# A small crossbar DMA transpose of the input added to the sync engine's opening loads, with its own SBUF tile and semaphore

A Trainium2 kernel in raw Bass, reviewed for correctness before it was run.

## The reference

~~~python
import numpy as np
import jax
import jax.numpy as jnp
def _softmax(x, axis=-1):
    return jax.nn.softmax(x, axis=axis)
def _gelu(x):
    return jax.nn.gelu(x, approximate=True)
def _silu(x):
    return jax.nn.silu(x)
def _sigmoid(x):
    return jax.nn.sigmoid(x)
def _layernorm(x, axis=-1, eps=1e-05):
    m = jnp.mean(x, axis=axis, keepdims=True)
    v = jnp.var(x, axis=axis, keepdims=True)
    return (x - m) / jnp.sqrt(v + eps)
def _scatter_add(tgt, idx, src, axis=0):
    return tgt.at[idx].add(src)
def _segment_sum(src, seg, n):
    return jax.ops.segment_sum(src, seg, n)
kernel_name = 'mk_adaln_attn_ffn_d1_seqx_r8_38d985'
def setup_inputs(seed: int=0):
    np.random.seed(seed)
    _w = jnp.asarray
    def _rec_inputs():
        import jax
        import jax.numpy as jnp
        _rk = jax.random.key(seed)
        x = -7.109e-05 + 0.9999 * jax.random.normal(jax.random.fold_in(_rk, 1), (128, 32, 512), jnp.float32)
        _lenS = 32 - jax.random.randint(jax.random.fold_in(_rk, 7), (128,), 0, max(1, 32 // 4) + 1, jnp.int32)
        _lenS2 = 32 - jax.random.randint(jax.random.fold_in(_rk, 8), (128,), 0, max(1, 32 // 4) + 1, jnp.int32)
        itok_B_0_15 = jax.random.randint(jax.random.fold_in(_rk, 11), (128,), 0, 16, jnp.int32)
        itok_B_3_7 = jax.random.randint(jax.random.fold_in(_rk, 12), (128,), 3, 8, jnp.int32)
        return (x, itok_B_0_15, itok_B_3_7)
    x, itok_B_0_15, itok_B_3_7 = _rec_inputs()
    def _L0_cond_setup():
        import jax, jax.numpy as jnp
        import numpy as np
        B, C, T = (64, 32, 512)
        S, D = (16, 32)
        key = jax.random.key(seed)
        k1, k2, k3 = jax.random.split(key, 3)
        x = jax.random.normal(k1, (B, C, T), dtype=jnp.float32)
        condition = jax.random.randint(k2, (B,), 0, S, dtype=jnp.int64)
        bound = float(np.sqrt(6.0 / C))
        weights = jax.random.uniform(k3, (S, C, D), dtype=jnp.float32, minval=-bound, maxval=bound)
        return {'x': x, 'condition': condition, 'weights': weights}
    _L0_cond_all = _L0_cond_setup()
    _L0_cond_in = {k: v for k, v in _L0_cond_all.items() if k in ('weights',)}
    del _L0_cond_all
    def _L0_attn_setup():
        import jax, jax.numpy as jnp
        import numpy as np
        import math
        D_MODEL = 512
        N_HEADS = 32
        HEAD_DIM = D_MODEL // N_HEADS
        CLIP_QKV = 8.0
        ALIBI_BIAS_MAX = 8
        LN_EPS = 1e-05
        def _alibi_slopes(total_num_heads: int, alibi_bias_max: int) -> jnp.ndarray:
            next_p2 = 2 ** math.ceil(math.log2(total_num_heads))
            m = jnp.arange(1, next_p2 + 1, dtype=jnp.float32) * (alibi_bias_max / next_p2)
            slopes = 1.0 / jnp.power(2.0, m)
            if next_p2 != total_num_heads:
                slopes = jnp.concatenate([slopes[1::2], slopes[::2]])[:total_num_heads]
            return slopes
        def _layer_norm(x, w, b):
            mu = jnp.mean(x, axis=-1, keepdims=True)
            var = jnp.var(x, axis=-1, keepdims=True)
            return (x - mu) * jax.lax.rsqrt(var + LN_EPS) * w + b
        key = jax.random.key(seed)
        k0, k1, k2 = jax.random.split(key, 3)
        B, S = (2, 256)
        return {'hidden_states': jax.random.normal(k0, (B, S, D_MODEL), dtype=jnp.float32), 'w_qkv': jax.random.normal(k1, (3 * D_MODEL, D_MODEL), dtype=jnp.float32) * 0.02, 'q_ln_w': jnp.ones((D_MODEL,), jnp.float32), 'q_ln_b': jnp.zeros((D_MODEL,), jnp.float32), 'k_ln_w': jnp.ones((D_MODEL,), jnp.float32), 'k_ln_b': jnp.zeros((D_MODEL,), jnp.float32), 'w_out': jax.random.normal(k2, (D_MODEL, D_MODEL), dtype=jnp.float32) * 0.02}
    _L0_attn_all = _L0_attn_setup()
    _L0_attn_in = {k: v for k, v in _L0_attn_all.items() if k in ('w_qkv', 'q_ln_w', 'q_ln_b', 'k_ln_w', 'k_ln_b', 'w_out')}
    del _L0_attn_all
    def _L0_cond2_setup():
        import jax, jax.numpy as jnp
        import numpy as np
        MAX_LORAS, OUT, IN = (8, 512, 512)
        B, S = (4, 256)
        key = jax.random.key(seed)
        k1, k2, k3 = jax.random.split(key, 3)
        x = jax.random.normal(k1, (B, S, IN), dtype=jnp.float32)
        weight = jax.random.normal(k2, (MAX_LORAS, OUT, IN), dtype=jnp.float32) * 0.02
        adapter_ids = jax.random.randint(k3, (B,), 0, MAX_LORAS, dtype=jnp.int32)
        return {'x': x, 'weight': weight, 'adapter_ids': adapter_ids}
    _L0_cond2_all = _L0_cond2_setup()
    _L0_cond2_in = {k: v for k, v in _L0_cond2_all.items() if k in ('weight',)}
    del _L0_cond2_all
    def _L0_ffn_setup():
        import jax, jax.numpy as jnp
        import numpy as np
        HID, INT, LAT, NE, K = (512, 1024, 256, 8, 2)
        LN_EPS = 1e-05
        def _layernorm(x, gamma, beta):
            mu = jnp.mean(x, axis=-1, keepdims=True)
            var = jnp.var(x, axis=-1, keepdims=True)
            return (x - mu) * jax.lax.rsqrt(var + LN_EPS) * gamma + beta
        key = jax.random.key(seed)
        ks = jax.random.split(key, 8)
        s = lambda d: 1.0 / np.sqrt(d)
        return {'hidden_states': jax.random.normal(ks[0], (4, 256, HID), jnp.float32), 'gate_w': jax.random.normal(ks[1], (HID, NE), jnp.float32) * s(HID), 'up_w': jax.random.normal(ks[2], (HID, INT), jnp.float32) * s(HID), 'down_w': jax.random.normal(ks[3], (INT, HID), jnp.float32) * s(INT), 'fc1_w': jax.random.normal(ks[4], (HID, LAT), jnp.float32) * s(HID), 'fc2_w': jax.random.normal(ks[5], (LAT, HID), jnp.float32) * s(LAT), 'expert_w': jax.random.normal(ks[6], (LAT, LAT), jnp.float32), 'ln_gamma': jnp.ones((HID,), jnp.float32), 'ln_beta': jnp.zeros((HID,), jnp.float32)}
    _L0_ffn_all = _L0_ffn_setup()
    _L0_ffn_in = {k: v for k, v in _L0_ffn_all.items() if k in ('gate_w', 'up_w', 'down_w', 'fc1_w', 'fc2_w', 'expert_w', 'ln_gamma', 'ln_beta')}
    del _L0_ffn_all
    return {'x': x, 'itok_B_0_15': itok_B_0_15, 'itok_B_3_7': itok_B_3_7, 'L0_cond_weights': _L0_cond_in['weights'], 'L0_attn_w_qkv': _L0_attn_in['w_qkv'], 'L0_attn_q_ln_w': _L0_attn_in['q_ln_w'], 'L0_attn_q_ln_b': _L0_attn_in['q_ln_b'], 'L0_attn_k_ln_w': _L0_attn_in['k_ln_w'], 'L0_attn_k_ln_b': _L0_attn_in['k_ln_b'], 'L0_attn_w_out': _L0_attn_in['w_out'], 'L0_cond2_weight': _L0_cond2_in['weight'], 'L0_ffn_gate_w': _L0_ffn_in['gate_w'], 'L0_ffn_up_w': _L0_ffn_in['up_w'], 'L0_ffn_down_w': _L0_ffn_in['down_w'], 'L0_ffn_fc1_w': _L0_ffn_in['fc1_w'], 'L0_ffn_fc2_w': _L0_ffn_in['fc2_w'], 'L0_ffn_expert_w': _L0_ffn_in['expert_w'], 'L0_ffn_ln_gamma': _L0_ffn_in['ln_gamma'], 'L0_ffn_ln_beta': _L0_ffn_in['ln_beta']}
def reference(x, itok_B_0_15, itok_B_3_7, L0_cond_weights, L0_attn_w_qkv, L0_attn_q_ln_w, L0_attn_q_ln_b, L0_attn_k_ln_w, L0_attn_k_ln_b, L0_attn_w_out, L0_cond2_weight, L0_ffn_gate_w, L0_ffn_up_w, L0_ffn_down_w, L0_ffn_fc1_w, L0_ffn_fc2_w, L0_ffn_expert_w, L0_ffn_ln_gamma, L0_ffn_ln_beta):
    import jax
    import jax.numpy as jnp
    def _L0_cond_ref(x, condition, weights):
        import jax, jax.numpy as jnp
        import numpy as np
        B, C, T = (64, 32, 512)
        S, D = (16, 32)
        W = weights[condition]
        return jnp.einsum('bct,bcd->bdt', x, W)
    def _L0_attn_ref(hidden_states, w_qkv, q_ln_w, q_ln_b, k_ln_w, k_ln_b, w_out):
        import jax, jax.numpy as jnp
        import numpy as np
        import math
        D_MODEL = 512
        N_HEADS = 32
        HEAD_DIM = D_MODEL // N_HEADS
        CLIP_QKV = 8.0
        ALIBI_BIAS_MAX = 8
        LN_EPS = 1e-05
        def _alibi_slopes(total_num_heads: int, alibi_bias_max: int) -> jnp.ndarray:
            next_p2 = 2 ** math.ceil(math.log2(total_num_heads))
            m = jnp.arange(1, next_p2 + 1, dtype=jnp.float32) * (alibi_bias_max / next_p2)
            slopes = 1.0 / jnp.power(2.0, m)
            if next_p2 != total_num_heads:
                slopes = jnp.concatenate([slopes[1::2], slopes[::2]])[:total_num_heads]
            return slopes
        def _layer_norm(x, w, b):
            mu = jnp.mean(x, axis=-1, keepdims=True)
            var = jnp.var(x, axis=-1, keepdims=True)
            return (x - mu) * jax.lax.rsqrt(var + LN_EPS) * w + b
        B, S, D = hidden_states.shape
        qkv = jnp.einsum('bsd,ed->bse', hidden_states, w_qkv)
        qkv = jnp.clip(qkv, -CLIP_QKV, CLIP_QKV)
        q, k, v = jnp.split(qkv, 3, axis=-1)
        q = _layer_norm(q, q_ln_w, q_ln_b)
        k = _layer_norm(k, k_ln_w, k_ln_b)
        q = q.reshape(B, S, N_HEADS, HEAD_DIM)
        k = k.reshape(B, S, N_HEADS, HEAD_DIM)
        v = v.reshape(B, S, N_HEADS, HEAD_DIM)
        scale = HEAD_DIM ** (-0.5)
        scores = jnp.einsum('bqhd,bkhd->bhqk', q, k) * scale
        pos = jnp.arange(S)
        rel = pos[None, :] - pos[:, None]
        slopes = _alibi_slopes(N_HEADS, ALIBI_BIAS_MAX)
        bias = slopes[:, None, None] * rel.astype(jnp.float32)
        causal = rel <= 0
        scores = jnp.where(causal[None, None], scores + bias[None], -jnp.inf)
        probs = jax.nn.softmax(scores, axis=-1)
        attn = jnp.einsum('bhqk,bkhd->bqhd', probs, v).reshape(B, S, D)
        return jnp.einsum('bsd,ed->bse', attn, w_out)
    def _L0_cond2_ref(x, weight, adapter_ids):
        import jax, jax.numpy as jnp
        import numpy as np
        MAX_LORAS, OUT, IN = (8, 512, 512)
        B, S = (4, 256)
        w = weight[adapter_ids]
        return jnp.einsum('bsi,boi->bso', x, w)
    def _L0_ffn_ref(hidden_states, gate_w, up_w, down_w, fc1_w, fc2_w, expert_w, ln_gamma, ln_beta):
        import jax, jax.numpy as jnp
        import numpy as np
        HID, INT, LAT, NE, K = (512, 1024, 256, 8, 2)
        LN_EPS = 1e-05
        def _layernorm(x, gamma, beta):
            mu = jnp.mean(x, axis=-1, keepdims=True)
            var = jnp.var(x, axis=-1, keepdims=True)
            return (x - mu) * jax.lax.rsqrt(var + LN_EPS) * gamma + beta
        logits = jnp.einsum('bsh,he->bse', hidden_states, gate_w)
        routing_weights, selected_experts = jax.lax.top_k(logits, K)
        h = jax.nn.relu(jnp.einsum('bsh,hi->bsi', hidden_states, up_w)) ** 2
        shared_out = jnp.einsum('bsi,ih->bsh', h, down_w)
        x_latent = jnp.einsum('bsh,hl->bsl', hidden_states, fc1_w)
        expert_out = jnp.einsum('bsl,lm->bsm', x_latent, expert_w)
        moe_out = expert_out * jnp.sum(routing_weights, axis=-1, keepdims=True)
        routed_out = jnp.einsum('bsl,lh->bsh', moe_out, fc2_w)
        return _layernorm(shared_out + routed_out, ln_gamma, ln_beta)
    x = x + _L0_attn_ref(_L0_cond_ref(x, itok_B_0_15, L0_cond_weights), L0_attn_w_qkv, L0_attn_q_ln_w, L0_attn_q_ln_b, L0_attn_k_ln_w, L0_attn_k_ln_b, L0_attn_w_out)
    x = x + _L0_ffn_ref(_L0_cond2_ref(x, L0_cond2_weight, itok_B_3_7), L0_ffn_gate_w, L0_ffn_up_w, L0_ffn_down_w, L0_ffn_fc1_w, L0_ffn_fc2_w, L0_ffn_expert_w, L0_ffn_ln_gamma, L0_ffn_ln_beta)
    return x
_drawn_inputs = setup_inputs
def setup_inputs(seed=0):
    import zlib
    import numpy as np
    out = dict(_drawn_inputs(seed))
    spreads = {'L0_attn_q_ln_w': (1.0, 0.6),
     'L0_attn_q_ln_b': (0.0, 0.548),
     'L0_attn_k_ln_w': (1.0, 0.574),
     'L0_attn_k_ln_b': (0.0, 0.8),
     'L0_ffn_ln_gamma': (1.0, 0.2),
     'L0_ffn_ln_beta': (0.0, 0.1)}
    factors = {}
    for name, (base, spread) in spreads.items():
        noise = np.random.default_rng([zlib.crc32(name.encode()), seed]).standard_normal(out[name].shape)
        drawn = base * np.exp(spread * noise) if base else spread * noise
        out[name] = jnp.asarray(drawn.astype(out[name].dtype))
    for name, factor in factors.items():
        out[name] = (out[name] * factor).astype(out[name].dtype)
    return out
~~~

## The kernel before

This version passed the check below.

Parts that the change does not touch are left out, as marked.

~~~python
from contextlib import ExitStack
import numpy as np
import concourse.bass as bass
from concourse import mybir
F32 = mybir.dt.float32
F32R = mybir.dt.float32r
BF16 = mybir.dt.bfloat16
I32 = mybir.dt.int32
ALU = mybir.AluOpType
ACT = mybir.ActivationFunctionType
AX = mybir.AxisListType
P = 128
BATCHES, SEQ, DM = 128, 32, 512
TOKENS = BATCHES * SEQ
BPT = P // SEQ
TILES = TOKENS // P
KC = DM // P
HEADS, HD = 32, 16
HPC = P // HD
HG = HEADS // BPT
ROWS = 2
HPR = HPC // ROWS
RP = P // ROWS
VD = HD + 1
VW = BPT * VD
STYLES = 16
ADAPTERS = 8
SLOTS = (BATCHES + ADAPTERS * (BPT - 1)) // BPT
INNER = 1024
FC = INNER // P
LAT = 256
LC = LAT // P
EXPERTS = 8
GROUP = 4
GROUPS = TILES // GROUP
UP_CHUNKS = KC * INNER // DM
ROUTE_CHUNKS = KC
CHUNKS = UP_CHUNKS + ROUTE_CHUNKS + FC
CLIP = 8.0
SCALE = HD ** -0.5
EPS = 1e-5
MASKED = -1e30
ABSENT = 2.0 ** 17
C_BIAS = 0
C_IDENT = C_BIAS + HEADS * SEQ
C_WMASK = C_IDENT + P
C_ROW = C_WMASK + P
C_SLOT = C_ROW + P
C_VAL = C_SLOT + SLOTS * BPT
C_COL = C_VAL + SEQ
C_PMOD = C_COL + 1
C_POW = C_PMOD + 1
C_SIZE = C_POW + 2
def head_order():
    n = np.arange(HEADS).reshape(KC, ROWS, HPR)
    return n.transpose(1, 0, 2).reshape(-1)
def feature_order():
    c, r, d, h = np.meshgrid(np.arange(KC), np.arange(ROWS), np.arange(HD), np.arange(HPR), indexing="ij")
    return ((c * HPC + r * HPR + h) * HD + d).reshape(-1)
def constants():
    p = np.arange(P)
    q = p % SEQ
    c = np.zeros((P, C_SIZE), np.float32)
    m = np.arange(1, HEADS + 1, dtype=np.float32) * np.float32(8 / HEADS)
    slopes = (np.float32(1.0) / np.power(np.float32(2.0), m)).astype(np.float32)
    rel = (np.arange(SEQ)[None, :] - q[:, None]).astype(np.float32)
    bias = slopes[head_order()][None, :, None] * rel[:, None, :]
    c[:, C_BIAS:C_IDENT] = np.where(rel[:, None, :] <= 0, bias, np.float32(MASKED)).reshape(P, -1)
    c[:, C_IDENT:C_WMASK] = np.eye(P)
    own = p[:, None] // SEQ == np.arange(BPT)[None, :]
    c[:, C_WMASK:C_ROW] = np.repeat(own, SEQ, axis=1)
    c[:, C_ROW:C_SLOT] = p[None, :]
    c[:, C_SLOT:C_VAL] = np.arange(SLOTS * BPT)[None, :]
    c[:, C_VAL:C_COL] = (SEQ * p - ABSENT)[:, None]
    c[:, C_COL] = p
    c[:, C_PMOD] = q
    c[:, C_POW:C_POW + 2] = -0.5
    return c
def program(nc, x, style_ids, adapter_ids, style_w, wqkv, wo, qk_ln, w2, w_up, w_down, fc1t, expert,
            fc2, gate, ffn_ln, consts, out):
    x1_rows = nc.dram_tensor("x1_rows", [TOKENS, DM], F32, kind="Internal").ap()
    y_rows = nc.dram_tensor("y_rows", [TOKENS, DM], F32, kind="Internal").ap()
    route_rows = nc.dram_tensor("route_rows", [P, KC, DM], F32, kind="Internal").ap()
    ffn_parts = [nc.dram_tensor(f"ffn_{n}", [CHUNKS, P, DM], F32, kind="Internal").ap() for n in ("high", "low")]
    top = ExitStack()
    def tiles_in(stack):
        def sb(name, shape, dt=F32):
            return stack.enter_context(nc.sbuf_tensor(name, shape, dt))
        return sb
    sb = tiles_in(top)
    def psum(name, shape, dt=F32):
        return top.enter_context(nc.psum_tensor(name, shape, dt))
    def sem(name):
        return top.enter_context(nc.semaphore(name))
    cst = sb("cst", [P, C_SIZE])
    ident = cst[:, C_IDENT:C_WMASK]
    bias = cst[:, C_BIAS:C_IDENT].rearrange("p (h k) -> p h k", h=HEADS)
    qkln = sb("qkln", [P, 4 * KC])
    slot_rows = sb("slot_rows", [P, SLOTS], I32)
    slot_adapter = sb("slot_adapter", [1, SLOTS], I32)
    bank = [psum(f"bank{i}", [P, DM]) for i in range(2, 8)]
    pair = psum("pair", [P, 2, DM])
    B2, B3, B4, B5, B6, B7 = (b[:, :] for b in bank)
    tile_rows = sb("tile_rows", [P, TILES], I32)
    style_idx = sb("style_idx", [P, TILES], I32)
    gate_raw = sb("gate_raw", [P, KC, EXPERTS])
    gate_hl = sb("gate_hl", [P, KC, 2, EXPERTS], F32R)
    early = ExitStack()
    esb = tiles_in(early)
    fc1_sb = esb("fc1_sb", [P, LC, DM])
    fc2_sb = esb("fc2_sb", [P, LC, DM])
    latT = esb("latT", [P, LC, DM])
    ex_sb = esb("ex_sb", [P, LC, LAT])
    early.close()
    loaded = ExitStack()
    w2t = tiles_in(loaded)("w2t", [P, KC, DM])
    loaded.close()
    w2_lo = sb("w2_lo", [P, KC, DM], F32R)
    w2_hi = sb("w2_hi", [P, KC, DM], F32R)
    xgT_hi = sb("xgT_hi", [P, DM], F32R)
    xgT_lo = sb("xgT_lo", [P, DM], F32R)
    xg = [sb(f"xg{i}", [P, DM]) for i in range(2)]
    ys = [sb(f"ys{i}", [P, DM]) for i in range(2)]
    XR, VR = 8, 5
    att = ExitStack()
    asb = tiles_in(att)
    wqkv_hi = asb("wqkv_hi", [P, 3, KC, DM], F32R)
    wqkv_lo = asb("wqkv_lo", [P, 3, KC, DM], F32R)
    h_hi = [asb(f"h_hi{i}", [P, KC, P], F32R) for i in range(2)]
    h_lo = [asb(f"h_lo{i}", [P, KC, P], F32R) for i in range(2)]
    xt = [asb(f"xt{i}", [P, DM]) for i in range(4)]
    qn = [asb(f"qn{i}", [P, DM]) for i in range(2)]
    kn = [asb(f"kn{i}", [P, DM]) for i in range(2)]
    style_rows = [asb(f"style_rows{i}", [P, SEQ]) for i in range(XR)]
    style_bd = [asb(f"style_bd{i}", [P, BPT, SEQ]) for i in range(2)]
    vf = [asb(f"vf{i}", [P, DM]) for i in range(2)]
    q_hi = asb("q_hi", [P, KC, P], BF16)
    q_lo = asb("q_lo", [P, KC, P], BF16)
    wo_hi = asb("wo_hi", [P, BPT, DM], F32R)
    wo_lo = asb("wo_lo", [P, BPT, DM], F32R)
    v_hl = [asb(f"v_hl{i}", [P, 2, HEADS, VD], BF16) for i in range(VR)]
    prep = ExitStack()
    psb = tiles_in(prep)
    stage = [psb(f"stage{i}", [P, KC, DM]) for i in range(4)]
    ids_row = psb("ids_row", [P, BATCHES], I32)
    ids_col = psb("ids_col", [P, 1], I32)
    style_col = psb("style_col", [P, 1], I32)
    idr = psb("idr", [P, BATCHES])
    idc = psb("idc", [P, 1])
    stylec = psb("stylec", [P, 1])
    keyr = psb("keyr", [P, BATCHES])
    keyc = psb("keyc", [P, 1])
    before = psb("before", [P, BATCHES])
    after = psb("after", [P, BATCHES])
    same = psb("same", [P, BATCHES])
    rank = psb("rank", [P, 1])
    sorted_row = psb("sorted_row", [P, 1])
    at_rank = psb("at_rank", [P, BATCHES])
    style_of = psb("style_of", [P, SEQ])
    row_of = psb("row_of", [P, SEQ])
    within = psb("within", [P, 1])
    within_i = psb("within_i", [P, 1], I32)
    place_i = psb("place_i", [P, 1], I32)
    place = psb("place", [P, 1])
    first = psb("first", [P, 1])
    earlier = psb("earlier", [P, 1])
    slot_no = psb("slot_no", [P, 1])
    column = psb("column", [P, 1])
    onehot = psb("onehot", [P, SLOTS * BPT])
    scaled = psb("scaled", [P, TILES])
    table_f = [psb(f"table_f{i}", [P, SLOTS]) for i in range(4)]
    prep.close()
    k_hl = asb("k_hl", [P, 2, KC * P], BF16)
    probsT = asb("probsT", [P, HEADS * SEQ])
    kx = asb("kx", [P, HPR, 2, KC * P], BF16)
    probs = asb("probs", [P, HEADS, SEQ])
    xt += [asb(f"xt{i}", [P, DM]) for i in (4, 5)]
    vx = asb("vx", [P, BPT, 2, HEADS, VD], BF16)
    p_hi = asb("p_hi", [P, HEADS * SEQ], BF16)
    p_lo = asb("p_lo", [P, HEADS * SEQ], BF16)
    xt.append(asb("xt6", [P, DM]))
    stats = [asb(f"stats{i}", [P, 2, 6]) for i in range(2)]
    mean_var = [asb(f"mean_var{i}", [P, 2, 2]) for i in range(2)]
    var_eps = [asb(f"var_eps{i}", [P, 2]) for i in range(2)]
    neg_mean = [asb(f"neg_mean{i}", [P, 2]) for i in range(2)]
    rstd = [asb(f"rstd{i}", [P, 2]) for i in range(2)]
    shift = [asb(f"shift{i}", [P, 2]) for i in range(2)]
    row_max = asb("row_max", [P, HEADS])
    recip = asb("recip", [P, 2, 4, BPT])
    on = asb("on", [P, BPT, HG, HD])
    o_hi = asb("o_hi", [P, BPT, P], F32R)
    o_lo = asb("o_lo", [P, BPT, P], F32R)
    xt.append(asb("xt7", [P, DM]))
    x1t = [asb(f"x1t{i}", [P, DM]) for i in range(2)]
    att.close()
    TOK = GROUP * P
    u_hi, u_lo = [None] * FC, [None] * FC
    def u_tiles(chunks, parts=("u_hi", "u_lo")):
        for f in chunks:
            for n in parts:
                {"u_hi": u_hi, "u_lo": u_lo}[n][f] = sb(f"{n}{f}", [P, TOK], F32R)
    up_hi = sb("up_hi", [P, UP_CHUNKS, DM], F32R)
    u_tiles(range(4), ("u_hi",))
    up_lo = sb("up_lo", [P, UP_CHUNKS, DM], F32R)
    u_tiles(range(4), ("u_lo",))
    yt = sb("yt", [P, GROUP, DM])
    yT_hi, yT_lo = [sb("yT_hi0", [P, KC, TOK], F32R)], [sb("yT_lo0", [P, KC, TOK], F32R)]
    act = [sb(f"act{i}", [P, TOK]) for i in range(2)]
    u_tiles([4])
    yT_hi.append(sb("yT_hi1", [P, KC, TOK], F32R))
    yT_lo.append(sb("yT_lo1", [P, KC, TOK], F32R))
    route_hi = sb("route_hi", [P, ROUTE_CHUNKS, DM], F32R)
    route_lo = sb("route_lo", [P, ROUTE_CHUNKS, DM], F32R)
    sb("pad", [P, 160])
    down_hi = sb("down_hi", [P, FC, DM], F32R)
    down_lo = sb("down_lo", [P, FC, DM], F32R)
    u_tiles(range(5, FC))
    gates = sb("gates", [2 * EXPERTS, TOK])
    gates_t = sb("gates_t", [P, GROUP, 2 * EXPERTS])
    logits = sb("logits", [P, GROUP, EXPERTS])
    best = sb("best", [P, GROUP, 8])
    weight = [sb(f"weight{i}", [P, GROUP]) for i in range(2)]
    fstats = sb("fstats", [P, 6])
    fmv = [sb(f"fmv{i}", [P, 2]) for i in range(2)]
    fve = [sb(f"fve{i}", [P, 1]) for i in range(2)]
    frstd = [sb(f"frstd{i}", [P, 1]) for i in range(2)]
    first_y = ExitStack()
    yt_first = tiles_in(first_y)("yt_first", [P, GROUP, DM])
    first_y.close()
    total = [sb(f"total{i}", [P, DM]) for i in range(2)]
    ot = [sb(f"ot{i}", [P, DM]) for i in range(2)]
    rounding = ExitStack()
    rsb = tiles_in(rounding)
    w_low = rsb("w_low", [P, DM], F32R)
    w_high = rsb("w_high", [P, DM], F32R)
    rounding.close()
    last_k = ExitStack()
    k_last = tiles_in(last_k)("k_last", [P, 2, KC * P], BF16)
    last_k.close()
    x1g = [sb(f"x1g{i}", [P, DM]) for i in range(2)]
    w_raw = x1g[0]
    lnw = cst[:, C_BIAS:C_IDENT].rearrange("p (a n) -> p a n", a=2)
    route_f = [ys[0], ys[1], total[0], total[1]]
    s_cst, s_ids, s_masks, s_qkln = sem("s_cst"), sem("s_ids"), sem("s_masks"), sem("s_qkln")
    s_fc1, s_fc2, s_lat, s_latc = sem("s_fc1"), sem("s_fc2"), sem("s_lat"), sem("s_latc")
    s_route, s_routec, s_kept = sem("s_route"), sem("s_routec"), sem("s_kept")
    s_stage = [sem(f"s_stage{i}") for i in range(4)]
    s_whi, s_wlo = sem("s_whi"), sem("s_wlo")
    s_t = sem("s_t")
    s_tp = sem("s_tp")
    s_tables = sem("s_tables")
    STEP_AT_RANK, STEP_FIRST, STEP_ONEHOT = 9, 21, 24
    a_x = [sem(f"a_load{i}") for i in range(XR)]
    a_store = [sem(f"a_store{i}") for i in range(2)]
    names = ("style", "h", "hhi", "hlo", "pq", "pk", "pv", "cq", "ck", "bn", "aggr", "eps", "neg", "rstd", "shift",
             "qn", "kn", "tq", "tk", "qT", "kT", "qhi", "qlo", "khi", "klo", "kx", "cv", "vhi",
             "vlo", "vx", "s", "sb", "max", "sub", "exp", "pT", "phi", "plo", "o", "rec",
             "on", "ot", "ohi", "olo", "r", "x1", "ones", "zero")
    A = {n: sem(f"a_{n}") for n in names}
    PER = {"bn": 2, "sb": 2, "on": 2, "kx": 16 * HPR, "vx": 16 * BPT}
    T = TILES
    LAG = 6
    LAST = T - LAG - 1
    EARLY = 5
    def slot_up(m):
        return LAST + 1 + 2 * m
    def slot_down(m):
        return LAST + 2 + 2 * m
    def upto(e, name, i):
        if i >= 0:
            e.wait_ge(A[name], PER.get(name, 1) * (i + 1))
    r_raw, r_high, r_bank, r_low, r_kept = (sem(f"r_{n}") for n in ("raw", "high", "bank", "low", "kept"))
    m_gate, m_ghi, m_glo = sem("m_gate"), sem("m_ghi"), sem("m_glo")
    m_up, m_route, m_down = sem("m_up"), sem("m_route"), sem("m_down")
    d_zero, d_w2, d_x = sem("d_zero"), sem("d_w2"), [sem("d_x0"), sem("d_x1")]
    d_y = [sem("d_y0"), sem("d_y1")]
    d_t, d_tc, d_tl, d_m, d_mc = sem("d_t"), sem("d_tc"), sem("d_tl"), sem("d_m"), sem("d_mc")
    d_whi, d_wlo = sem("d_whi"), sem("d_wlo")
    f_ln, f_y = sem("f_ln"), sem("f_y")
    f_x1 = [sem(f"f_res{i}") for i in range(2)]
    f_out = [sem(f"f_out{i}") for i in range(2)]
    fn = ("t", "hi", "lo", "g", "gc", "gt", "gtc", "log", "best", "w", "u", "relu", "act", "uhi", "ulo", "rp", "dr", "route",
          "tot", "bn", "aggr", "eps", "rstd", "gam", "bet", "res")
    S = {n: sem(f"f_{n}_") for n in fn}
    def turned(m, c):
        return (B4, B5)[c % 2] if m else (B4, B6, B5, B3)[c]
    def rows_of(m):
        return yt if m else yt_first
    def first_up(m):
        return 0 if m else EARLY
    def turns(m, f):
        if m:
            return (f - 2,) if 0 <= f - 2 < KC else ()
        return {5: (0,), 6: (1,), 7: (2, 3)}[f]
    def slot_at(m):
        return (1, 3) if m else (5, 6)
    def last_slot(m):
        return min((BPT * GROUP * (m + 1) - 1 + (ADAPTERS - 1) * (BPT - 1)) // BPT, SLOTS - 1)
    with nc.Block() as block:
        @block.sync
        def _(e):
            e.dma_start(cst[:, C_WMASK:C_SIZE], consts[:, C_WMASK:C_SIZE]).then_inc(s_cst, 16)
            for dst, src in ((ids_row[:, :], adapter_ids.broadcast_to([P, BATCHES])),
                             (ids_col[:, :], adapter_ids.rearrange("o b -> b o")),
                             (style_col[:, :], style_ids.rearrange("o b -> b o"))):
                e.dma_start(dst, src).then_inc(s_ids, 16)
            for dst, src in ((ex_sb, expert), (fc1_sb, fc1t)):
                e.dma_start(dst[:, :, :], src).then_inc(s_fc1, 16)
            def load_stage(n):
                e.dma_start(stage[n][:, :, :], wqkv[:, n] if n < 3 else wo).then_inc(s_stage[n], 16)
            load_stage(0)
            e.dma_start(fc2_sb[:, :, :], fc2).then_inc(s_fc2, 16)
            load_stage(1)
            e.wait_ge(a_x[0], 32)
            load_stage(2)
            e.dma_start(qkln[:, :], qk_ln).then_inc(s_qkln, 16)
            e.dma_start(cst[:, 0:C_WMASK], consts[:, 0:C_WMASK]).then_inc(s_masks, 16)
            load_stage(3)
            for c in range(KC):
                e.wait_ge(s_routec, c + 1)
                e.dma_start(route_rows[:, c, :], route_f[c][:, :]).then_inc(s_kept, 16)
            e.dma_start(gate_raw[:, :, :], gate).then_inc(m_gate, 16)
            e.wait_ge(s_tables, 2)
            e.wait_ge(s_route, KC)
            def load_w2(s):
                if s:
                    e.wait_ge(d_m, s)
                adapter = e.value_load(slot_adapter[0:1, s:s + 1], min_val=0, max_val=ADAPTERS - 1)
                e.dma_start(w2t[:, :, :].rearrange("p (o c) n -> p o (c n)", o=1),
                            w2[:, bass.ds(adapter, 1), :]).then_inc(d_w2, 16)
            def load_chunk(n):
                if n:
                    e.wait_ge(r_kept, 32 * n)
                if n < UP_CHUNKS:
                    half = DM * (n % 2)
                    src = w_up[:, n // 2, half:half + DM]
                elif n < UP_CHUNKS + ROUTE_CHUNKS:
                    e.wait_ge(s_kept, 16 * KC)
                    src = route_rows[:, n - UP_CHUNKS, :]
                else:
                    src = w_down[:, n - UP_CHUNKS - ROUTE_CHUNKS, :]
                e.dma_start(w_raw[:, :], src).then_inc(r_raw, 16)
            def keep_chunk(n):
                e.wait_ge(r_high, n + 1)
                e.dma_start(ffn_parts[0][n], w_high[:, :].bitcast(F32)).then_inc(r_kept, 16)
                e.wait_ge(r_low, n + 1)
                e.dma_start(ffn_parts[1][n], w_low[:, :].bitcast(F32)).then_inc(r_kept, 16)
            def load_y(m):
                rows = slice(TOK * m, TOK * m + TOK)
                if m == 0:
                    e.wait_ge(s_kept, 16 * KC)
                elif m == 1:
                    upto(e, "pv", T - 1)
                else:
                    e.wait_ge(S["t"], KC * m)
                for s in (last_slot(m) - 1, last_slot(m)):
                    e.wait_ge(d_y[s % 2], 16 * (s // 2 + 1))
                e.dma_start(rows_of(m)[:, :, :], y_rows[rows, :].rearrange("(t p) n -> p t n", p=P)).then_inc(f_y, 16)
            def load_x1(n):
                if n >= 2:
                    e.wait_ge(S["res"], n - 1)
                e.dma_start(x1g[n % 2][:, :], x1_rows[P * n:P * n + P, :]).then_inc(f_x1[n % 2], 16)
            def spread_k(t):
                upto(e, "khi", t)
                upto(e, "klo", t)
                upto(e, "s", t - 1)
                src = k_hl if t < T - 1 else k_last
                for h in range(HPR):
                    e.dma_start(kx[h::HPR, h, :, :], src[h::HPR, :, :]).then_inc(A["kx"], 16)
            def spread_v(t):
                upto(e, "vhi", t)
                upto(e, "vlo", t)
                upto(e, "o", t - 1)
                for b in range(BPT):
                    rows = slice(SEQ * b, SEQ * b + SEQ)
                    e.dma_start(vx[rows, b, :, :, :], v_hl[t % VR][rows, :, :, :]).then_inc(A["vx"], 16)
            def store_x1(t):
                upto(e, "x1", t)
                e.dma_start(x1_rows[P * t:P * t + P, :], x1t[t % 2][:, :]).then_inc(a_store[t % 2], 16)
            for i in range(T):
                if i >= LAG - 1:
                    store_x1(i - 5)
                if i == 2:
                    e.wait_ge(A["ones"], 2 * VR)
                    e.wait_ge(A["zero"], 2)
                if i >= 2:
                    spread_k(i - 2)
                if 0 <= i - 4 < CHUNKS:
                    load_chunk(i - 4)
                if i >= 3:
                    spread_v(i - 3)
                if i == T - 4:
                    load_y(0)
                if i == T - 1:
                    load_y(1)
                if i >= LAG - 1:
                    load_w2(i - LAG + 1)
                if 0 <= i - 4 < CHUNKS:
                    keep_chunk(i - 4)
            spread_k(T - 2)
            store_x1(T - 5)
            spread_v(T - 3)
            spread_k(T - 1)
            spread_v(T - 2)
            store_x1(T - 4)
            store_x1(T - 3)
            spread_v(T - 1)
            upto(e, "sb", T - 1)
            e.dma_start(cst[:, C_BIAS:C_IDENT], ffn_ln.broadcast_to([P, 2 * DM])).then_inc(f_ln, 16)
            store_x1(T - 2)
            store_x1(T - 1)
            for m in range(GROUPS):
                if m == 0:
                    for n in range(2):
                        e.wait_ge(a_store[n], 16 * (T // 2))
                    e.wait_ge(r_kept, 32 * CHUNKS)
                    upto(e, "kx", T - 1)
                for n in range(GROUP * m, GROUP * m + 2):
                    load_x1(n)
                if slot_down(m) < SLOTS:
                    load_w2(slot_down(m))
                if slot_up(m + 1) < SLOTS:
                    load_w2(slot_up(m + 1))
                load_x1(GROUP * m + 2)
                load_x1(GROUP * m + 3)
                if m + 2 < GROUPS:
                    load_y(m + 2)
        @block.tensor
        def _(e):
            def style(t):
                e.wait_ge(a_x[t % XR], 32 * (t // XR + 1))
                upto(e, "style", t)
                if t > LAG + 1:
                    e.wait_ge(d_tl, t - LAG - 1)
                upto(e, "hlo", t - 1)
                for c in range(KC):
                    m = e.matmul(B7[:, P * c:P * c + P], xt[t % XR][:, P * c:P * c + P],
                                 style_bd[t % 2][:, :, :].rearrange("p j d -> p (j d)"), start=True, stop=True)
                m.then_inc(A["h"], 1)
            def project(t, n, into, name):
                upto(e, "hlo", t)
                e.wait_ge(s_wlo, n + 1)
                hi, lo = h_hi[t % 2], h_lo[t % 2]
                for c in range(KC):
                    for k, (a, b) in enumerate(((hi, wqkv_hi), (hi, wqkv_lo), (lo, wqkv_hi))):
                        m = e.matmul(into, a[:, c, :], b[:, n, c, :], start=(c == 0 and k == 0),
                                     stop=(c == KC - 1 and k == 2))
                m.then_inc(A[name], 1)
            def values(t, half):
                if half == 0:
                    upto(e, "phi", t)
                    upto(e, "plo", t)
                    upto(e, "vx", t)
                    upto(e, "sb", min(t + 1, T - 1))
                    if t == T - 1:
                        upto(e, "on", t - 1)
                for g in range(HG // 2 * half, HG // 2 * half + HG // 2):
                    dst = pair[:, g // 4, VW * (g % 4):VW * (g % 4) + VW]
                    for k, (a, n) in enumerate(((p_hi, 0), (p_lo, 0), (p_hi, 1))):
                        for j in range(BPT):
                            h = BPT * g + j
                            m = e.matmul(dst[SEQ * j:SEQ * j + SEQ, :], a[:, SEQ * h:SEQ * h + SEQ],
                                         vx[:, :, n, h, :], start=(k == 0), stop=(k == 2),
                                         skip_group_check=True)
                if half:
                    m.then_inc(A["o"], 1)
            def turn_values(t):
                upto(e, "on", t)
                upto(e, "olo", t - 1)
                if t:
                    e.wait_ge(r_low, min(t, CHUNKS))
                for b in range(BPT):
                    m = e.transpose(B4[:, P * b:P * b + P],
                                    on[:, b, :, :].rearrange("p g d -> p (g d)"), ident)
                m.then_inc(A["ot"], 1)
            def out_project(t):
                upto(e, "olo", t)
                e.wait_ge(s_wlo, 4)
                upto(e, "x1", t - 1)
                for j in range(BPT):
                    for k, (a, b) in enumerate(((o_hi, wo_hi), (o_hi, wo_lo), (o_lo, wo_hi))):
                        m = e.matmul(B6, a[:, j, :], b[:, j, :], start=(j == 0 and k == 0),
                                     stop=(j == BPT - 1 and k == 2))
                m.then_inc(A["r"], 1)
            def turn_qk(t, src, done, into, name):
                upto(e, done, t)
                e.wait_ge(s_masks, 16)
                for c in range(KC):
                    m = e.transpose(into[:, P * c:P * c + P], src[:, P * c:P * c + P], ident)
                m.then_inc(A[name], 1)
            def scores(t, half):
                if half == 0:
                    for n in ("qhi", "qlo", "kx"):
                        upto(e, n, t)
                    upto(e, "on", t - 2)
                for c in range(KC // 2 * half, KC // 2 * half + KC // 2):
                    for k, (a, n) in enumerate(((q_hi, 0), (q_lo, 0), (q_hi, 1))):
                        for j in range(BPT):
                            q = slice(SEQ * j, SEQ * j + SEQ)
                            for g in range(ROWS):
                                rows = slice(RP * g, RP * g + RP)
                                m = e.matmul(pair[q, g, P * c:P * c + P], a[rows, c, q],
                                             kx[rows, :, n, P * c + SEQ * j:P * c + SEQ * j + SEQ],
                                             start=(k == 0), stop=(k == 2), skip_group_check=True)
                if half:
                    m.then_inc(A["s"], 1)
            def turn_slot(s, into):
                e.wait_ge(d_x[s % 2], 16 * (s // 2 + 1))
                if s <= LAST:
                    upto(e, "hlo", min(s + LAG + 1, T - 1))
                for c in range(KC):
# ... lines 512 to 614 left out
            for j in range(BPT):
                q = slice(SEQ * j, SEQ * j + SEQ)
                e.matmul(B2[q, 0:TILES], cst[:, C_VAL:C_COL], at_rank[:, j::BPT], start=True, stop=True)
                m = e.matmul(B3[q, 0:TILES], style_of[:, :], at_rank[:, j::BPT], start=True, stop=True)
            m.then_inc(s_tp, 1)
            latent()
            e.wait_ge(s_t, STEP_FIRST)
            e.matmul(B4[:, 0:1], after[:, :], first[:, :], start=True, stop=True).then_inc(s_tp, 1)
            make_route(0)
            style(0)
            e.wait_ge(s_t, STEP_ONEHOT)
            for j in range(BPT):
                e.matmul(B5[SEQ * j:SEQ * j + SEQ, 0:SLOTS], row_of[:, :], onehot[:, j::BPT],
                         start=True, stop=True)
            e.matmul(B6[0:1, 0:SLOTS], idc[:, :], onehot[:, 0::BPT], start=True, stop=True) \
                .then_inc(s_tp, 1)
            make_route(1)
# ... lines 632 to 1423 left out
def kernel(x, itok_B_0_15, itok_B_3_7, L0_cond_weights, L0_attn_w_qkv, L0_attn_q_ln_w, L0_attn_q_ln_b,
# ... lines 1425 to 1457 left out
    aps = {n: nc.dram_tensor(f"in_{n}", v.shape, mybir.dt.from_np(v.dtype), kind="ExternalInput").ap()
           for n, v in arrays.items()}
    aps["out"] = nc.dram_tensor("out", (TOKENS, DM), F32, kind="ExternalOutput").ap()
# ... lines 1461 to 1464 left out
~~~

## The change

The change issues one hardware DMA transpose from the sync queue near the start of the kernel. It views a 64 by 64 fp32 corner of `x` as a 64 by 128 block of uint16 and writes its transpose into a new tile `dmy` of 128 partitions by 64 elements. The transfer has its own semaphore `s_dmy`. The tile feeds no later step, so the computation around it stays as it was.

~~~diff
--- before.py
+++ after.py
@@ -116,8 +116,9 @@
     w2t = tiles_in(loaded)("w2t", [P, KC, DM])
     loaded.close()
     w2_lo = sb("w2_lo", [P, KC, DM], F32R)
     w2_hi = sb("w2_hi", [P, KC, DM], F32R)
+    dmy = sb("dmy", [P, 64], mybir.dt.uint16)
     xgT_hi = sb("xgT_hi", [P, DM], F32R)
     xgT_lo = sb("xgT_lo", [P, DM], F32R)
     xg = [sb(f"xg{i}", [P, DM]) for i in range(2)]
     ys = [sb(f"ys{i}", [P, DM]) for i in range(2)]
@@ -307,8 +308,10 @@
             for dst, src in ((ex_sb, expert), (fc1_sb, fc1t)):
                 e.dma_start(dst[:, :, :], src).then_inc(s_fc1, 16)
             def load_stage(n):
                 e.dma_start(stage[n][:, :, :], wqkv[:, n] if n < 3 else wo).then_inc(s_stage[n], 16)
+            s_dmy = sem("s_dmy")
+            e.dma_start(dmy[:, :], x[0:64, 0:64].bitcast(mybir.dt.uint16), transpose=True).then_inc(s_dmy, 16)
             load_stage(0)
             e.dma_start(fc2_sb[:, :, :], fc2).then_inc(s_fc2, 16)
             load_stage(1)
             e.wait_ge(a_x[0], 32)
~~~

## The check

The check is the build for the chip, then a run in the instruction-level simulator with its race detector on. The run must end, and the outputs must be finite and agree with the reference within bounds. The ways it can end:

A. it passes
B. a data race: two accesses to the same memory (SBUF, PSUM or DRAM) that nothing orders, a PSUM bank conflict among them
C. a semaphore race: a wait that different increments can meet, or an increment or clear that is not ordered with a wait and can change what the wait sees
D. deadlock or hang: instructions wait on each other for ever, whether the build finds the cycle, the simulator stops, or the run times out
E. NaN or inf turns up in an output or on the way
F. wrong values: finite, but they differ from the reference by more than the check allows
G. a read of memory that was never written or still holds another tile's data, or an access out of bounds
H. the build refuses the kernel: no space, an operand or instruction that the hardware rules do not allow, or a check of the builder such as low-precision accumulation
I. the chip stops the program with an error

## The review, before the run

**Readers and writers of `dmy`.** The DMA is its only writer, and no line shown reads it. The remaining question is whether its bytes alias another tensor.
- From the base after `gate_hl`, the closed `early` stack holds `fc1_sb` 4096, `fc2_sb` 4096, `latT` 4096 and `ex_sb` 2048 bytes, so it ends at 14336.
- `w2t` and `w2_lo` take 0 to 8192, and `w2_hi` takes 8192 to 16384.
- `dmy` takes 16384 to 16512. This is above everything in `early` and is never handed out again, because it belongs to `top`.

**Overlays further up.** Everything after `dmy` moves by 128 bytes. The attention, prep, FFN, `rounding`, `last_k` and `first_y` regions all start above it and move together. Relations such as `down_hi` placed over `kx` by `sb("pad", [P, 160])` are therefore kept. 128 is a multiple of 32 and 64, so no new padding appears.

**Space per partition.**
- The persistent tiles up to `gate_hl` take about 7392 bytes.
- The two `w2` tiles take 16384, and `xgT`, `xg` and `ys` take 12288. That is about 36064 before `att`.
- The attention region adds about 159300 and the FFN region about 175320, so the old end is near 211400.
- Padding of small tiles adds a few hundred bytes, and `dmy` adds 128.
- The Trainium skill's SBUF page gives about 208 KiB usable, which is 212992. The tile fits with roughly 1 KB to spare.

**Transpose legality.** This place deserves the least trust, because builder rules decide it.
- The skill's DMA page asks for HWDGE issue, an SBUF destination, a 2-byte dtype, a partition dimension that is a multiple of 16, and 32-byte alignment.
- The issuer is `@block.sync`, and the destination is SBUF.
- `x[0:64, 0:64].bitcast(mybir.dt.uint16)` should become [64, 128] with a contiguous last dimension. Its transpose [128, 64] matches `dmy`. 64 and 128 are multiples of 16, and the free size reaches a full 128.
- The offset 7392 + 16384 is a multiple of 32.
- Two doubts remain. The page names bf16 and fp16 where this uses uint16, and the bitcast narrows the element, while the other bitcasts shown keep 4 bytes.

**Shape of `x`.** The lines that build the arrays are not shown. The row-table constant `SEQ * p - ABSENT` and the [TOKENS, DM] output point to a flat [4096, 512] view, so 0:64 is in range. A 3-D `x` with 32 rows in dimension 1 would not allow it.

**Semaphore.** `s_dmy` receives one increment of 16 and has no wait, so no wait can be met by the wrong increment. It is created inside the sync function but entered on `top`, like the others, and is not shared. About 135 semaphores are in use.

**Transfer still in flight at the end.** Nothing waits for this DMA. No later access to `dmy` could conflict with it.

**Other transpose streams.** Two transposing streams in flight can corrupt each other. The visible sync DMAs are plain, and the visible `e.transpose` calls are TensorE work. No remote writes appear.

**DRAM side.** `x` is an external input that is only read, so reads beside the gathers do not race.

**Deadlock.** The sync queue gains no wait. `load_stage(0)` and the loads after it are delayed only by one small issue, and all their counts (`s_ids`, `s_fc1`, `s_stage`) are unchanged.

**Numerics and uninitialised reads.** No result depends on `dmy`. The uint16 view prevents fp32 halves from being read as NaN floats. The source is initialised input.

Chances: A 0.75, B 0.03, C 0.03, D 0.02, E 0.01, F 0.02, G 0.02, H 0.11, I 0.01.

Forecast: A

## The result

The version passed the check.

## An earlier try

An earlier version of this change produced NaN or inf:

~~~text
NonfiniteError: in_x has 19 nan elements, 0.23193359375%
~~~

From that version to this one:

~~~diff
--- before.py
+++ after.py
@@ -111,19 +111,19 @@
     fc2_sb = esb("fc2_sb", [P, LC, DM])
     latT = esb("latT", [P, LC, DM])
     ex_sb = esb("ex_sb", [P, LC, LAT])
     early.close()
     loaded = ExitStack()
     w2t = tiles_in(loaded)("w2t", [P, KC, DM])
     loaded.close()
     w2_lo = sb("w2_lo", [P, KC, DM], F32R)
     w2_hi = sb("w2_hi", [P, KC, DM], F32R)
-    dmy = sb("dmy", [P, 64], BF16)
+    dmy = sb("dmy", [P, 64], mybir.dt.uint16)
     xgT_hi = sb("xgT_hi", [P, DM], F32R)
     xgT_lo = sb("xgT_lo", [P, DM], F32R)
     xg = [sb(f"xg{i}", [P, DM]) for i in range(2)]
     ys = [sb(f"ys{i}", [P, DM]) for i in range(2)]
     XR, VR = 8, 5
     att = ExitStack()
     asb = tiles_in(att)
     wqkv_hi = asb("wqkv_hi", [P, 3, KC, DM], F32R)
     wqkv_lo = asb("wqkv_lo", [P, 3, KC, DM], F32R)
@@ -304,19 +304,19 @@
             for dst, src in ((ids_row[:, :], adapter_ids.broadcast_to([P, BATCHES])),
                              (ids_col[:, :], adapter_ids.rearrange("o b -> b o")),
                              (style_col[:, :], style_ids.rearrange("o b -> b o"))):
                 e.dma_start(dst, src).then_inc(s_ids, 16)
             for dst, src in ((ex_sb, expert), (fc1_sb, fc1t)):
                 e.dma_start(dst[:, :, :], src).then_inc(s_fc1, 16)
             def load_stage(n):
                 e.dma_start(stage[n][:, :, :], wqkv[:, n] if n < 3 else wo).then_inc(s_stage[n], 16)
             s_dmy = sem("s_dmy")
-            e.dma_start(dmy[:, :], x[0:64, 0:64].bitcast(BF16), transpose=True).then_inc(s_dmy, 16)
+            e.dma_start(dmy[:, :], x[0:64, 0:64].bitcast(mybir.dt.uint16), transpose=True).then_inc(s_dmy, 16)
             load_stage(0)
             e.dma_start(fc2_sb[:, :, :], fc2).then_inc(s_fc2, 16)
             load_stage(1)
             e.wait_ge(a_x[0], 32)
             load_stage(2)
             e.dma_start(qkln[:, :], qk_ln).then_inc(s_qkln, 16)
             e.dma_start(cst[:, 0:C_WMASK], consts[:, 0:C_WMASK]).then_inc(s_masks, 16)
             load_stage(3)
             for c in range(KC):
~~~

## Which parts matter

Each of these was run through the same check:

- the change without its part at lines 311 to 311 (from `load_stage(0)`) of the kernel before: passed the check

## Why

**The dtype of the view decides it.** The call is `e.dma_start(dmy[:, :], x[0:64, 0:64].bitcast(mybir.dt.uint16), transpose=True)`. The earlier try differed in only two places: the tile and the bitcast were BF16. It ended with `NonfiniteError: in_x has 19 nan elements, 0.23193359375%`.

The percentage is exactly 19 / 8192, and 64 × 64 fp32 values seen as 2-byte elements are 8192 elements. The error therefore concerns the view that the transpose reads, not an output.

The NaNs come from the low halves of finite fp32 words. Such a half is almost arbitrary bits, and as a bf16 it has an all-ones exponent about once in 256. Over 4096 low halves that predicts about 16, which agrees with 19. The high half of a finite word keeps its exponent and so cannot be NaN. As uint16 the same bytes have no NaN encoding, and this version passed.

**Shape of `x`.** The denominator also closes this point. A [128, 32, 512] `x` would not allow the slice `[0:64, 0:64]`, so that layout is ruled out, and the flat [4096, 512] layout fits the 8192 two-byte elements. The [64, 128] view transposes to the [128, 64] of `dmy`.

**Memory of `dmy`.** Stacked in order from the base after `gate_hl`, the closed `early` tiles end at 4096 + 4096 + 4096 + 2048 = 14336 bytes. `w2_lo` and `w2_hi` fill 0 to 16384, so `dmy` starts at 16384, above all of them. It belongs to `top` and no line shown reads it.

The slip to avoid is placing `dmy` before `w2_lo`. It would then lie over `fc1_sb`, whose load is issued just before on the same queue. Nothing orders the two writes, which would be a race (not run).

**The shift of later tiles.** Everything after `w2_hi` moves by 128 bytes together. The overlays keep their relative places, for example `down_hi` over `kx` by way of `sb("pad", [P, 160])`. The end rises from about 211384 to about 211512 bytes, before any padding of small tiles. The run that keeps the tile but leaves out the transpose passed, so the shift alone did no harm in this check.

**Semaphore.** `s_dmy` gets one increment of 16 from one DMA and has no wait. No wait can be met by the wrong increment. The sync queue gains no wait either, and the new DMA increments only `s_dmy`, so the counts behind `s_ids`, `s_fc1` and `s_stage` are unchanged.

**Numerics.** No value shown flows out of `dmy`, so the outputs do not depend on the transpose.

**What is not settled.** The runs do not show whether the bytes in `dmy` are the correct transpose, since nothing compares them. They do not show what the BF16 version's outputs would have been, since it stopped at the read. The large part left out was not inspected for other transposing DMAs; the pass shows only that the check raised nothing there.

## On a chip

The Trainium skill's DMA page names bf16 and fp16 as the 2-byte types for a DMA transpose on the ucode path, so a uint16 transpose on a chip rests on nothing shown. The same page says two transposing streams in flight can silently corrupt each other; no second one appears in the code shown, but much of the code is left out.

## The review in hindsight

The forecast was right. The step that matters most is "The uint16 view prevents fp32 halves from being read as NaN floats." That is the exact difference between this version and the earlier try that failed with 19 NaN elements.

The finding that the shift keeps the overlays is supported by the run that kept the tile without the transpose. Nothing writes `dmy` in that run, so the placement sum, with `dmy` at 16384 against an `early` end of 14336, rests on the code and on the pass of the full version. The count of about 135 semaphores also checks out.

One weakness is emphasis. The dtype point got a single sentence at the end, while the place named as least trusted was the builder's view of uint16 and of the narrowing bitcast. The build accepted both. The shape of `x` was left conditional, which was fair with the array-building lines left out.

## What to carry to other kernels

When a DMA moves fp32 bytes as 2-byte elements, an integer view has no NaN encoding, but check that the path takes that dtype on the chip. A bf16 view turns some low halves of finite words into NaN, and a check on what a transfer reads can fail even when nothing uses the result. When a nonfinite error gives a count and a percentage, divide them to get the element count and match it to a view in the code. When a tile is added among overlaid allocations, work out its address against the closed stacks below it and confirm that everything above moves together.
